# A change to a kernel

A Trainium2 kernel in raw Bass. Each change is traced through the code before it is run; then its result is given, and at the end why.

## The inputs

From the reference program:

~~~python
kernel_name = 'mk_seq_postln_d1_jaxref_r4_0025b4'
~~~

The reference program's inputs, by name, type and shape:

~~~text
L0_attn_tokens: float32 [8, 1024, 256]
L0_attn_qkv_w: float32 [768, 256]
L0_attn_qkv_b: float32 [768]
L0_attn_out_w: float32 [256, 256]
L0_attn_out_b: float32 [256]
L0_ffn_w_gate: float32 [704, 256]
L0_ffn_w_up: float32 [704, 256]
L0_ffn_w_down: float32 [256, 704]
~~~

## The kernel

This version passes the check below. Parts that the changes do not touch are left out, as marked.

~~~python
from contextlib import ExitStack
import concourse.bass as bass
from concourse import mybir
ALU = mybir.AluOpType
ACT = mybir.ActivationFunctionType
AX_X = mybir.AxisListType.X
F32 = mybir.dt.float32
F16 = mybir.dt.float16
BF16 = mybir.dt.bfloat16
F32R = mybir.dt.float32r
P = 128
FP4_BLOCK = 16
BELOW = 1.0 - 2.0 ** -24
STEP_SCALE = 2.0 ** 22
STEP_FLOOR = STEP_SCALE * (1.0 + 2.0 ** -7)
QK_SCALE = 1024.0
LN_EPS = 1e-5
def attention_and_fp4_ffn(nc, x, xT, qkv_wT, qkv_b, out_wT, out_b, gate_up_w, down_w,
                          rope_cos, rope_sin, identity, out):
    D, TOKENS = xT.shape
    HD = 16
    SEQ = rope_cos.shape[1] // HD * P
    H = D // HD
    I = down_w.shape[1]
    DC = D // P
    IC = -(-I // P)
    HALF = I // 2
    KB = SEQ // P
    TILES = TOKENS // P
    PAIRS = H // 2
    GH = 4
    NQ = 512
    QT = NQ // P
    QH = SEQ // NQ
    UNITS = TILES
    GROUPS = H // GH
    assert GROUPS * QH == KB and TOKENS // SEQ * KB == UNITS and KB // QH == QT == GROUPS
    QN = 4 * HD
    NB_I, NB_D = I // FP4_BLOCK, D // FP4_BLOCK
    GU_TILES = 2 * I // P
    W_TILES = GU_TILES + DC
    SM_SCALE = float(HD) ** -0.5 / QK_SCALE ** 2
    K_BASE = H * 4 * HD
    QK_SHIFT = K_BASE + HD
    ATTN = KB
    C0 = ATTN + QT
    C1, CQ, C2, C3, C4 = (C0 + k for k in (1, 2, 3, 4, 5))
    STEPS = UNITS + C4
    W_PLAN = {ATTN: [None, 0]} | {ATTN + k: [2 * k - 1, 2 * k] for k in range(1, W_TILES // 2 + 1)}
    W_LAST = max(W_PLAN)
    assert W_TILES % 2 == 1 and W_LAST < C2
    def item(u, lag, n=UNITS):
        return u - lag if 0 <= u - lag < n else None
    with ExitStack() as ctx:
        def sb(name, shape, dt=F32):
            return ctx.enter_context(nc.sbuf_tensor(name, shape, dt))
        def sem(name):
            return ctx.enter_context(nc.semaphore(name))
        ident = sb("ident", [P, P])
        wqkv_hi, wqkv_lo = sb("wqkv_hi", [P, DC, 3 * D], F32R), sb("wqkv_lo", [P, DC, 3 * D], F32R)
        wout = sb("wout", [P, DC, D])
        wgu_hi = sb("wgu_hi", [P, DC, 2 * I], F32R)
        wgu_lo = sb("wgu_lo", [P, DC, 2 * I], F32R)
        wdn_hi = sb("wdn_hi", [P, IC, D], F32R)
# ... lines 65 to 84 left out
        VROW = H * (HD + 1) + HD - 1
        vbuf = sb("vbuf", [P, 2 * KB, VROW])
        prob = sb("prob", [P, 3, GH, NQ])
        osb = sb("osb", [P, NQ])
# ... lines 89 to 94 left out
        xqT_hi, xqT_lo = sb("xqT_hi", [P, DC, P], F32R), sb("xqT_lo", [P, DC, P], F32R)
        h = sb("h", [P, 2, IC * P])
        hqT_hi, hqT_lo = sb("hqT_hi", [P, IC, P], F32R), sb("hqT_lo", [P, IC, P], F32R)
        y2 = sb("y2", [P, 2, D])
        x_am, x_sc = sb("x_am", [P, NB_D]), sb("x_sc", [P, NB_D])
        x_v, x_e = sb("x_v", [P, D]), sb("x_e", [P, D], BF16)
        h_am, h_sc = sb("h_am", [P, NB_I]), sb("h_sc", [P, NB_I])
        h_v, h_e = sb("h_v", [P, I]), sb("h_e", [P, I], BF16)
        carrier = sb("carrier", [P, 1])
        st1 = sb("st1", [P, 6])
        mv1 = sb("mv1", [P, 2])
        ve1 = sb("ve1", [P, 1])
        rs1 = sb("rs1", [P, 1])
        st2 = sb("st2", [P, 6])
        mv2 = sb("mv2", [P, 2])
        ve2 = sb("ve2", [P, 1])
        rs2 = sb("rs2", [P, 1])
        wqkv_in = prob[:].rearrange("p j h n -> p (j h n)")[:, 0:DC * 3 * D].rearrange("p (c n) -> p c n", c=DC)
        scores = ctx.enter_context(nc.psum_tensor("scores", [P, 2, 2, NQ], F32))
        pv = ctx.enter_context(nc.psum_tensor("pv", [P, NQ], F32))
        bank = [ctx.enter_context(nc.psum_tensor(f"bank{i}", [P, 512], F32)) for i in range(3)]
        BA, BB, BC = bank
        oS = nc.dram_tensor("attn_outT", [TOKENS // SEQ * H * 2 * HD, SEQ], F32).ap()
        rS = nc.dram_tensor("inverse_sums", [TOKENS // SEQ * H, SEQ], F32).ap()
        QUANT = ["reduce", "scale", "inverse", "below", "v", "t", "r", "out"]
        ORDER = {
            "pe_qk": ["qk"], "pe_v": ["v"],
            "pe_sc": [f"s{j}{p}" for j in range(KB) for p in range(2)],
            "pe_pv": [f"o{j}" for j in range(KB)],
            "pe_c1": ["attn_out"], "pe_xT": ["xT"],
            "pe_gate": ["g0", "u0", "g1", "u1"],
            "pe_hT": ["a", "b"], "pe_down": ["down"],
            "pe_wg": ["t"], "pe_wd": ["a", "b"],
            "act_xs": ["hi"], "act_sq": ["square"], "act_qk": ["hi"],
            "act_exp": [f"e{j}{p}" for j in range(KB) for p in range(2)],
            "act_post": ["osb"],
            "act_xe": ["e"], "act_he": ["e"], "act_we": ["e"],
            "act_xqT": ["hi"], "act_gate": ["t0", "t1"], "act_hT": ["a", "b"],
            "act_wg": ["hi"], "act_wd": ["a", "b"],
# ... lines 134 to 147 left out
        S = {name: sem(name) for name in ORDER}
        def wait(eng, name, step, i):
            if 0 <= i:
                eng.wait_ge(S[name], len(ORDER[name]) * i + ORDER[name].index(step) + 1)
# ... lines 152 to 164 left out
        N_LATE = 3
        N_SU_POOL = 3
        N_ORAW = 2 * DC
        def kT_landed(t):
            return d_kT[(t // KB) % 2][t % 2], 16 * (KB // 2 * (t // KB // 2) + t % KB // 2 + 1)
        def qT_landed(t):
            return d_qT[(t // QT) % 3][t % 2], 16 * (QT // 2 * (t // QT // 3) + t % QT // 2 + 1)
        def k_columns(t):
            first = (t // KB) % 2 * PAIRS
            return kT[:, first:first + PAIRS, t % KB * P:(t % KB + 1) * P]
        def q_columns(t):
            first = (t // QT) % 3 * PAIRS
            return qT[:, first:first + PAIRS, t % QT * P:(t % QT + 1) * P]
        def high_slots(t):
            return qk16[:, t % 2, :].rearrange("p (w n) -> p w n", w=2)[:, :, 0:K_BASE]\
                .rearrange("p w (h s d) -> p w h s d", s=4, d=HD)[:, :, :, 0:2, :]
        def sums_rows(dram, a, rows_a_head, row):
            head = (a // KB) * H + a % GROUPS * GH
            col = a // GROUPS % QH * NQ
            first = head * rows_a_head + row
            return dram[first:first + (GH - 1) * rows_a_head + 1:rows_a_head, col:col + NQ]\
                .rearrange("h (i n) -> h i n", n=GH * NQ // P)
        def low_parts(eng, t):
            for which, slots in ((1, slice(0, 4, 3)), (0, slice(2, 4))):
                heads = slice(which * H, (which + 1) * H)
                wait(eng, "act_qk", "hi", t)
                dst = qk16[:, t % 2, which * K_BASE:(which + 1) * K_BASE]\
                    .rearrange("p (h s d) -> p h s d", s=4, d=HD)[:, :, slots, :]
                eng.tensor_tensor(dst, qkn[:, heads, :][:, :, None, :].broadcast_to([P, H, 2, HD]),
                                  high_slots(t)[:, which, :, :, :], ALU.subtract).then_inc(S["lo"], 1)
        def rotate_cosine(eng, t):
            wait(eng, "vec_qk", "qk", t)
            wait(eng, "act_qk", "hi", t - 1)
            wait(eng, "lo", "lo_q", t - 1)
            table = cosb[:, t % KB:t % KB + 1, :].broadcast_to([P, 2 * H, HD])
            eng.tensor_tensor(rot_c[:].rearrange("p (h d) -> p h d", d=HD), qk[:].rearrange("p (h d) -> p h d", d=HD),
                              table, ALU.mult).then_inc(S["rot_c"], 1)
        def rotate(eng, t):
            wait(eng, "rot_c", "rot_c", t)
            wait(eng, "rot_s", "rot_s", t)
            eng.tensor_tensor(rot_c[:], rot_c[:], rot_s[:], ALU.add).then_inc(S["rot"], 1)
        def weight_shape(w):
            return (I, NB_I) if w < DC else (D, NB_D)
        def weights_of(u):
            return W_PLAN.get(u, [None, None])
        def first_half(flat):
            return flat[:].rearrange("p (c n) -> p c n", c=4)
        def second_half(flat):
            return flat[:, 0:(IC - 4) * P].rearrange("p (c n) -> p c n", c=IC - 4)
        def two_chunks(flat):
            return flat[:, 0:D].rearrange("p (c n) -> p c n", c=DC)
        block = ctx.enter_context(nc.Block())
        @block.sync
        def _(sp):
            def load_x(t):
                wait(sp, "vec_xs", "lo", t - 1)
                sp.dma_start(xT_s[:], xT[:, t * P:(t + 1) * P].rearrange("(c p) n -> p c n", p=P)).then_inc(d_xT, 16)
            def transpose(t):
# ... lines 223 to 225 left out
                wait(sp, "act_qk", "hi", t)
                wait(sp, "lo", "lo_k", t)
                if t % KB == 0:
                    wait(sp, "pe_sc", f"s{KB - 1}1", (t // KB - 1) * KB - 1)
                sp.dma_start_transpose(k_columns(t), flat[:, K_BASE:2 * K_BASE]).then_inc(kT_landed(t)[0], 16)
                wait(sp, "lo", "lo_q", t)
                if t % QT == 0:
                    wait(sp, "pe_sc", f"s{KB - 1}1", (t // QT - 2) * GROUPS - 1)
                sp.dma_start_transpose(q_columns(t), flat[:, 0:K_BASE]).then_inc(qT_landed(t)[0], 16)
            def load_weight(w):
                if w is None or w >= W_TILES:
                    return
                if w - 2 >= DC:
                    wait(sp, "pe_wg", "t", w - 2 - DC)
                else:
                    wait(sp, "pe_wd", "b", w - 2)
                rows = down_w[w * P:(w + 1) * P, :] if w < DC else gate_up_w[(w - DC) * P:(w - DC + 1) * P, :]
                sp.dma_start(h[:, w % 2, 0:weight_shape(w)[0]], rows).then_inc(d_w[w % 2], 16)
# ... lines 244 to 246 left out
            for dst, src in ((ident[:], identity), (wout[:], out_wT.rearrange("(c p) n -> p c n", p=P)),
                             (outb[:], out_b.partition_broadcast(P))):
                sp.dma_start(dst, src).then_inc(d_late, 16)
            load_weight(0)
            load_weight(1)
            for u in range(STEPS):
                a = item(u, ATTN + 1)
                if a is not None:
                    wait(sp, "act_post", "osb", a)
                    row = (a // KB * GROUPS + a % GROUPS) * (GH * 2 * HD)
                    col = a // GROUPS % QH * NQ
                    sp.dma_start(oS[row:row + P, col:col + NQ], osb[:]).then_inc(d_osb, 16)
                    sp.wait_ge(d_osb, 16 * (a + 1))
                    if a >= 2:
# ... lines 261 to 273 left out
                if t is not None:
# ... lines 275 to 277 left out
                            sp.wait_ge(d_rsum[i], 16 * (QT // 2) * (t // QT + 1))
                    columns = slice(t % KB * P, (t % KB + 1) * P)
                    values = oS[:, columns].rearrange("(g h r) n -> g h r n", h=PAIRS, r=2 * HD)
                    for c in range(DC):
                        sp.dma_start(oraw[:, c, :], values[t // KB * DC + c, :, 0:HD, :]).then_inc(d_oraw, 16)
                        first = t // KB * H + c * PAIRS
                        inverse = rS[first:first + PAIRS, None, columns].broadcast_to([PAIRS, HD, P])
                        sp.dma_start(osum[:, c, :], inverse).then_inc(d_oraw, 16)
                t = item(u, C1 - 1)
                if t is not None:
                    wait(sp, "vec_c1", "y", t - 1)
                    sp.dma_start(xb[:], x[t * P:(t + 1) * P, :]).then_inc(d_x, 16)
                t = item(u, C4)
                if t is not None:
                    wait(sp, "vec_c4", "out", t)
                    sp.dma_start(out[t * P:(t + 1) * P, :], y2[:, t % 2, :]).then_inc(d_out[t % 2], 16)
            for i in range(2):
                sp.wait_ge(d_out[i], 16 * (TILES // 2))
                sp.wait_ge(d_rsum[i], 16 * (UNITS // 2))
            sp.wait_ge(d_osb, 16 * UNITS)
        @block.tensor
        def _(pe):
            pe.wait_ge(su_vec, 3)
            def score(a, j):
                k_pair = a // KB % 2 * PAIRS + a % GROUPS * 2
                q_pair = a // GROUPS % 3 * PAIRS + a % GROUPS * 2
                if j == 0:
                    for t in (2, 1):
                        pe.wait_ge(*qT_landed((a // GROUPS + 1) * QT - t))
                if a % KB == 0:
                    pe.wait_ge(*kT_landed(a + j))
                for p in range(2):
                    wait(pe, "act_exp", f"e{(j - 1) % KB}{p}", a if j else a - 1)
                    for ab in range(2):
                        rows = slice(ab * QN, (ab + 1) * QN)
                        last = pe.matmul(scores[:, p, ab, :], kT[rows, k_pair + p, j * P:(j + 1) * P],
                                         qT[rows, q_pair + p, :], start=True, stop=True, tile_position=(ab * QN, 0))
                    last.then_inc(S["pe_sc"], 1)
            def output(a, j):
                if j == 0:
                    wait(pe, "act_post", "osb", a - 1)
                if a % KB == 0:
                    wait(pe, "vec_v", "v", a + j)
                wait(pe, "act_exp", f"e{j}1", a)
                for hh in range(GH):
                    r = 2 * HD * hh
                    first = (a % GROUPS * GH + hh) * (HD + 1)
                    values = vbuf[:, a // KB % 2 * KB + j, first:first + 2 * HD]
                    last = pe.matmul(pv[r:r + 2 * HD, :], values, prob[:, (a * KB + j) % 3, hh, :],
                                     start=j == 0, stop=j == KB - 1, tile_position=(0, r))
                last.then_inc(S["pe_pv"], 1)
            def project_parts(out_, lhsT, rhs, cols, chunks, of):
                for c in chunks:
                    for l, w in ((0, 0), (1, 0), (0, 1)):
                        last = pe.matmul(out_, lhsT[l][:, c, :], rhs[w][:, c, cols], start=(c, l, w) == (0, 0, 0),
                                         stop=(c, l, w) == (of - 1, 0, 1))
                return last
            def transposes(out_, src, chunks):
                for k, c in enumerate(chunks):
                    last = pe.transpose(out_[:, k * P:(k + 1) * P], src[:, c * P:(c + 1) * P], ident[:])
                return last
            def gate(t, i):
                if t is None:
                    return
                if i == 0:
                    wait(pe, "vec_xqT", "lo", t)
                    if t == 0:
                        wait(pe, "vec_wg", "lo", GU_TILES - 1)
                        wait(pe, "vec_wd", "b", DC - 1)
                else:
                    wait(pe, "vec_gate", "s0", t)
                project_parts(BB[:, 0:HALF], (xqT_hi, xqT_lo), (wgu_hi, wgu_lo),
                              slice(i * HALF, (i + 1) * HALF), range(DC), DC).then_inc(S["pe_gate"], 1)
            def up(t, i):
                if t is None:
                    return
                if i == 0:
                    wait(pe, "vec_c4", "y", t - 2)
                else:
                    wait(pe, "vec_gate", "h0", t)
                project_parts(BC[:, 0:HALF], (xqT_hi, xqT_lo), (wgu_hi, wgu_lo),
                              slice(I + i * HALF, I + (i + 1) * HALF), range(DC), DC).then_inc(S["pe_gate"], 1)
            def h_transposes(t, tb, part):
                if t is None:
                    return
                src = h[:, t % 2, :]
                if part == 0:
                    wait(pe, "vec_hq", "out", t)
                    wait(pe, "vec_v", "v", UNITS - 1 if tb is None else tb)
                    transposes(BA, src, range(4)).then_inc(S["pe_hT"], 1)
                else:
                    wait(pe, "vec_hT", "a", t)
                    transposes(BA, src, range(4, IC)).then_inc(S["pe_hT"], 1)
            def down(t, part):
                if t is None:
                    return
                if part == 0:
                    wait(pe, "vec_hT", "a", t)
                    wait(pe, "vec_gate", "h1", min(t + 1, TILES - 1))
                    if t == 0:
                        wait(pe, "vec_wd", "b", DC - 1)
                if part == 1:
                    wait(pe, "vec_hT", "b", t)
                last = project_parts(BC[:, 0:D], (hqT_hi, hqT_lo), (wdn_hi, wdn_lo), slice(0, D),
                                     ((0,), (1, 2, 3), (4, 5))[part], IC)
                if part == 2:
                    last.then_inc(S["pe_down"], 1)
            def attention_projection(t):
                if t is None:
                    return
                wait(pe, "vec_c0", "onT", t)
                wait(pe, "vec_gate", "s1", t - 2)
                if t == 0:
                    wait(pe, "vec_wd", "b", DC - 1)
                for c in range(DC):
                    last = pe.matmul(BB[:, 0:D], onT[:, c, :], wout[:, c, :], start=c == 0, stop=c == DC - 1)
                last.then_inc(S["pe_c1"], 1)
            def x_transposes(t):
                if t is None:
                    return
                wait(pe, "vec_xq", "out", t)
                wait(pe, "vec_c1", "y", min(t + 1, TILES - 1))
                transposes(BB, x_v, range(DC)).then_inc(S["pe_xT"], 1)
            def qk_projection(t, t3):
                if t is None:
                    return
                wait(pe, "vec_xs", "lo", t)
                wait(pe, "vec_v", "v", t - 1)
                if t3 is not None:
                    wait(pe, "vec_hT", "b", t3)
                project_parts(BA[:, 0:2 * D], (xT_hi, xT_lo), (wqkv_hi, wqkv_lo), slice(0, 2 * D), range(DC), DC)\
                    .then_inc(S["pe_qk"], 1)
            def v_projection(t):
                if t is None:
                    return
                wait(pe, "vec_qk", "qk", t)
                project_parts(BA[:, 0:D], (xT_hi, xT_lo), (wqkv_hi, wqkv_lo), slice(2 * D, 3 * D), range(DC), DC)\
                    .then_inc(S["pe_v"], 1)
            def weight_transposes(w):
                if w is None:
                    return
                wait(pe, "vec_w", "out", w)
                if w < DC:
                    wait(pe, "vec_wd", "b", w - 1)
                    transposes(BB, h[:, w % 2, :], range(4)).then_inc(S["pe_wd"], 1)
                    transposes(BC, h[:, w % 2, :], range(4, IC)).then_inc(S["pe_wd"], 1)
                else:
                    wait(pe, "vec_wd", "b", DC - 1)
                    wait(pe, "vec_wg", "lo", w - DC - 1)
                    transposes(BC, h[:, w % 2, :], range(DC)).then_inc(S["pe_wg"], 1)
            for u in range(STEPS):
                ta, tb, a, ap = item(u, 0), item(u, 1), item(u, ATTN), item(u, ATTN + 1)
                t1, tq, t2, t3 = item(u, C1), item(u, CQ), item(u, C2), item(u, C3)
                weights, earlier = weights_of(u), weights_of(u - 1)
                if u == ATTN:
                    pe.wait_ge(d_late, 16 * N_LATE)
                for m in range(KB // 2):
                    if a is not None:
                        score(a, 2 * m)
                    if m == 0 and ap is not None:
                        output(ap, KB - 2)
                        output(ap, KB - 1)
                    if m > 0 and a is not None:
                        output(a, 2 * m - 2)
                        output(a, 2 * m - 1)
                    if a is not None:
                        score(a, 2 * m + 1)
                    if m == 0:
                        gate(t2, 0)
                        h_transposes(t3, tb, 0)
                        up(t2, 0)
                        if u - 1 != W_LAST:
                            weight_transposes(earlier[1])
# ... lines 451 to 467 left out
        def _(act):
# ... lines 469 to 471 left out
            act.wait_ge(d_wqkv, 16 * DC)
            act.activation(wqkv_hi[:], wqkv_in, ACT.Copy).then_inc(su_act, 1)
            def exps(a, j):
                if a is None:
                    return
                wait(act, "pe_pv", f"o{(j - 3) % KB}", a if j >= 3 else a - 1)
                for p in range(2):
                    wait(act, "pe_sc", f"s{j}{p}", a)
                    act.activation(prob[:, (a * KB + j) % 3, 2 * p:2 * p + 2, :], scores[:, p, :, :], ACT.Exp,
                                   scale=SM_SCALE).then_inc(S["act_exp"], 1)
            def x_high(t):
                if t is None:
                    return
                act.wait_ge(d_xT, 16 * (t + 1))
                wait(act, "pe_v", "v", t - 1)
                act.activation(xT_hi[:], xT_s[:], ACT.Copy).then_inc(S["act_xs"], 1)
            def square(t):
                if t is None:
                    return
                wait(act, "vec_qk", "qk", t)
                wait(act, "rot", "rot", t - 1)
                act.activation(sq, qk[:].rearrange("p (h d) -> p h d", d=HD), ACT.Square)\
                   .then_inc(S["act_sq"], 1)
            def qk_high(t):
                if t is None:
                    return
                wait(act, "vec_norm", "norm", t)
                if t >= 2:
                    act.wait_ge(*kT_landed(t - 2))
                    act.wait_ge(*qT_landed(t - 2))
                src = rot_c[:].rearrange("p (w h d) -> p w h d", w=2, d=HD)[:, :, :, None, :].broadcast_to([P, 2, H, 2, HD])
                act.activation(high_slots(t), src, ACT.Copy).then_inc(S["act_qk"], 1)
            def attention_sums(a):
                if a is None:
                    return
                wait(act, "pe_pv", f"o{KB - 1}", a)
                if a > 0:
                    act.wait_ge(d_osb, 16 * a)
                act.activation(osb[:], pv[:], ACT.Copy).then_inc(S["act_post"], 1)
            def tanh(t, i):
                if t is None:
                    return
                wait(act, "pe_gate", f"g{i}", t)
                wait(act, "pe_hT", "b", t - 2)
                act.activation(h[:, t % 2, i * HALF:(i + 1) * HALF], BB[:, 0:HALF], ACT.Tanh, scale=0.5)\
                   .then_inc(S["act_gate"], 1)
            def steps_of(t, v, e, quant, name):
                if t is None:
                    return
                wait(act, quant, "v", t)
                act.activation(e, v, ACT.Abs, scale=STEP_SCALE).then_inc(S[name], 1)
            def xq_high(t):
                if t is None:
                    return
                wait(act, "pe_xT", "xT", t)
                wait(act, "pe_gate", "u1", t - 1)
                act.activation(xqT_hi[:], two_chunks(BB), ACT.Copy).then_inc(S["act_xqT"], 1)
            def h_high(t, part):
                if t is None:
                    return
                if part == 0:
                    wait(act, "pe_hT", "a", t)
                    wait(act, "pe_down", "down", t - 1)
                    act.activation(hqT_hi[:, 0:4, :], first_half(BA), ACT.Copy).then_inc(S["act_hT"], 1)
                else:
                    wait(act, "pe_hT", "b", t)
                    act.activation(hqT_hi[:, 4:IC, :], second_half(BA), ACT.Copy).then_inc(S["act_hT"], 1)
            def weight_steps(w):
                if w is None:
                    return
                n = weight_shape(w)[0]
                steps_of(w, h_v[:, 0:n], h_e[:, 0:n], "vec_w", "act_we")
            def weight_high(w):
                if w is None:
                    return
                if w < DC:
                    columns = slice(w * P, (w + 1) * P)
                    wait(act, "pe_wd", "a", w)
                    act.activation(wdn_hi[:, 0:4, columns], first_half(BB), ACT.Copy).then_inc(S["act_wd"], 1)
                    wait(act, "pe_wd", "b", w)
                    act.activation(wdn_hi[:, 4:IC, columns], second_half(BC), ACT.Copy).then_inc(S["act_wd"], 1)
                else:
                    columns = slice((w - DC) * P, (w - DC + 1) * P)
                    wait(act, "pe_wg", "t", w - DC)
                    act.activation(wgu_hi[:, :, columns], two_chunks(BC), ACT.Copy).then_inc(S["act_wg"], 1)
            for u in range(STEPS):
                ta, tb, a, ap = item(u, 0), item(u, 1), item(u, ATTN), item(u, ATTN + 1)
                tq, t2, t3 = item(u, CQ), item(u, C2), item(u, C3)
                weights, earlier = weights_of(u), weights_of(u - 1)
                if u < ATTN:
                    x_high(ta)
                    qk_high(item(u, 2))
                    square(ta)
                    continue
                if u == ATTN:
                    qk_high(item(u, 2))
                exps(a, 0)
                attention_sums(ap)
                exps(a, 1)
                tanh(t2, 0)
                h_high(t3, 0)
                weight_steps(weights[0])
                exps(a, 2)
                x_high(ta)
                steps_of(tq, x_v[:], x_e[:], "vec_xq", "act_xe")
                if u - 1 != W_LAST:
                    weight_high(earlier[1])
# ... lines 579 to 594 left out
        def _(dve):
            def quantize(src, dst, nb, floor, scratch, name, t, waits_e, waits_v, *part):
                am, sc, v, e = scratch
                n = nb * FP4_BLOCK
# ... lines 599 to 623 left out
            for i in range(2):
                dve.memset(h[:, i, I:IC * P], 0.0).then_inc(su_vec, 1)
            dve.wait_ge(d_wqkv, 16 * DC)
            dve.wait_ge(su_act, 1)
            dve.tensor_tensor(wqkv_lo[:], wqkv_in, wqkv_hi[:], ALU.subtract).then_inc(su_vec, 1)
            dve.wait_ge(d_bias, 16)
            dve.wait_ge(d_table, 32)
            dve.wait_ge(su_vec, 3)
            dve.wait_ge(su_pool, N_SU_POOL)
            def split_x(t):
                if t is None:
                    return
                wait(dve, "act_xs", "hi", t)
                wait(dve, "pe_v", "v", t - 1)
                dve.tensor_tensor(xT_lo[:], xT_s[:], xT_hi[:], ALU.subtract).then_inc(S["vec_xs"], 1)
            def add_qk_bias(t):
                if t is None:
                    return
                wait(dve, "pe_qk", "qk", t)
                wait(dve, "rot_c", "rot_c", t - 1)
                wait(dve, "rot_s", "rot_s", t - 1)
                wait(dve, "act_sq", "square", t - 1)
                dve.tensor_tensor(qk[:], BA[:, 0:2 * D], qkvb[:, 0:2 * D], ALU.add).then_inc(S["vec_qk"], 1)
            def add_v_bias(t):
                if t is None:
                    return
                wait(dve, "pe_v", "v", t)
                if t >= 2 * KB:
                    wait(dve, "pe_pv", f"o{KB - 1}", (t - 2 * KB) // KB * KB + KB - 1)
                heads = lambda ap: ap.rearrange("p (h d) -> p h d", h=H)
                row = heads(vbuf[:, t % (2 * KB), 0:H * (HD + 1)])[:, :, 0:HD]
                dve.tensor_tensor(row, heads(BA[:, 0:D]), heads(qkvb[:, 2 * D:3 * D]), ALU.add)\
                   .then_inc(S["vec_v"], 1)
            def rotate_sine(t):
                if t is None:
                    return
                wait(dve, "vec_qk", "qk", t)
                wait(dve, "ssq", "ssq", t)
                swapped = qk[:].rearrange("p (h d e) -> p h d e", d=HD // 2, e=2)[:, :, :, ::-1]
                table = sinb[:, t % KB:t % KB + 1, :].rearrange("p o (d e) -> p o d e", e=2)\
                    .broadcast_to([P, 2 * H, HD // 2, 2])
                dve.tensor_tensor(rot_s[:].rearrange("p (h d e) -> p h d e", d=HD // 2, e=2), swapped,
                                  table, ALU.mult).then_inc(S["rot_s"], 1)
            def squared_norms(t):
                if t is None:
                    return
                wait(dve, "act_sq", "square", t)
                wait(dve, "pool_rn", "clamp", t - 1)
                dve.tensor_reduce(ssq[:], sq, AX_X, ALU.add).then_inc(S["ssq"], 1)
            def normalise(t):
                if t is None:
                    return
                wait(dve, "rot", "rot", t)
                wait(dve, "pool_rn", "rnorm", t)
                dve.tensor_tensor(qkn, qkn,
                                  rnorm[:, t % 2, :, None].broadcast_to([P, 2 * H, HD]), ALU.mult)\
                   .then_inc(S["vec_norm"], 1)
            def invert_sums(a):
                if a is None:
                    return
                dve.wait_ge(d_sums[a % 2], 16 * (a // 2 + 1))
                dve.reciprocal(sums[:, a % 2, :], sums[:, a % 2, :]).then_inc(S["vec_sums"], 1)
            def divide(t):
                if t is None:
                    return
                dve.wait_ge(d_oraw, 16 * N_ORAW * (t + 1))
                wait(dve, "pe_c1", "attn_out", t - 1)
                dve.tensor_tensor(onT[:], oraw[:], osum[:], ALU.mult).then_inc(S["vec_c0"], 1)
            def attention_residual(t, *part):
                if t is None:
                    return
                row = x1[:, t % 4, :]
                if 0 in part:
                    wait(dve, "pe_c1", "attn_out", t)
                    wait(dve, "pool_xb", "xb", t)
                    wait(dve, "vec_c4", "y", t - 4)
                    dve.tensor_tensor(row, BB[:, 0:D], xb[:], ALU.add).then_inc(S["vec_c1"], 1)
                if 1 in part:
                    wait(dve, "vec_c1", "y", t)
                    dve.bn_stats(st1[:], row).then_inc(S["vec_c1"], 1)
                if 2 in part:
                    wait(dve, "vec_c1", "stats", t)
                    wait(dve, "vec_xn", "norm", t - 1)
                    dve.memset(carrier[:], 0.0)
                    dve.bn_aggr(mv1[:], st1[:]).then_inc(S["vec_c1"], 1)
            def first_norm(t):
                if t is None:
                    return
                row = x1[:, t % 4, :]
                wait(dve, "pool_c1", "rstd", t)
                dve.tensor_scalar(row, row, mv1[:, 0:1], rs1[:], ALU.subtract, ALU.mult).then_inc(S["vec_xn"], 1)
            def quantize_x1(t, *part):
                if t is None:
                    return
                if 0 in part:
                    wait(dve, "vec_xn", "norm", t)
                quantize(x1[:, t % 4, :], x_v[:], NB_D, 1e-12, (x_am, x_sc, x_v, x_e), "vec_xq", t,
                         lambda: wait(dve, "act_xe", "e", t), lambda: wait(dve, "pe_xT", "xT", t - 1), *part)
            def xqT_parts(t):
                if t is None:
                    return
                wait(dve, "act_xqT", "hi", t)
                wait(dve, "pe_gate", "u1", t - 1)
                dve.tensor_tensor(xqT_lo[:], two_chunks(BB), xqT_hi[:], ALU.subtract).then_inc(S["vec_xqT"], 1)
            def gated(t, i, part):
                if t is None:
                    return
                row = h[:, t % 2, i * HALF:(i + 1) * HALF]
                if part == 0:
                    wait(dve, "act_gate", f"t{i}", t)
                    dve.scalar_tensor_tensor(row, row, 1.0, BB[:, 0:HALF], ALU.add, ALU.mult)\
                       .then_inc(S["vec_gate"], 1)
                else:
                    wait(dve, "pe_gate", f"u{i}", t)
                    wait(dve, "vec_gate", f"s{i}", t)
                    dve.tensor_tensor(row, row, BC[:, 0:HALF], ALU.mult).then_inc(S["vec_gate"], 1)
            def quantize_h(t, *part):
                if t is None:
                    return
                row = h[:, t % 2, 0:I]
                if 0 in part:
                    wait(dve, "vec_gate", "h1", t)
                quantize(row, row, NB_I, 2e-12, (h_am, h_sc, h_v, h_e), "vec_hq", t,
                         lambda: wait(dve, "act_he", "e", t), lambda: None, *part)
            def hqT_parts(t, part):
                if t is None:
                    return
                if part == 0:
                    wait(dve, "act_hT", "a", t)
                    wait(dve, "pe_down", "down", t - 1)
                    dve.tensor_tensor(hqT_lo[:, 0:4, :], first_half(BA), hqT_hi[:, 0:4, :], ALU.subtract)\
                       .then_inc(S["vec_hT"], 1)
                else:
                    wait(dve, "act_hT", "b", t)
                    dve.tensor_tensor(hqT_lo[:, 4:IC, :], second_half(BA), hqT_hi[:, 4:IC, :], ALU.subtract)\
                       .then_inc(S["vec_hT"], 1)
            def ffn_residual(t, *part):
                if t is None:
                    return
                row = y2[:, t % 2, :]
                if 0 in part:
                    wait(dve, "pe_down", "down", t)
                    wait(dve, "vec_xn", "norm", t)
                    if t >= 2:
                        dve.wait_ge(d_out[t % 2], 16 * (t // 2))
                    dve.scalar_tensor_tensor(row, BC[:, 0:D], 0.5, x1[:, t % 4, :], ALU.mult, ALU.add)\
                       .then_inc(S["vec_c4"], 1)
                if 1 in part:
                    wait(dve, "vec_c4", "y", t)
                    dve.bn_stats(st2[:], row).then_inc(S["vec_c4"], 1)
                if 2 in part:
                    wait(dve, "vec_c4", "stats", t)
                    dve.memset(carrier[:], 0.0)
                    dve.bn_aggr(mv2[:], st2[:]).then_inc(S["vec_c4"], 1)
            def second_norm(t):
                if t is None:
                    return
                row = y2[:, t % 2, :]
                wait(dve, "pool_c4", "rstd", t)
                dve.tensor_scalar(row, row, mv2[:, 0:1], rs2[:], ALU.subtract, ALU.mult).then_inc(S["vec_c4"], 1)
            def weight_quantize(w, *part):
                if w is None:
                    return
                nb = weight_shape(w)[1]
                row = h[:, w % 2, 0:nb * FP4_BLOCK]
                if 0 in part:
                    dve.wait_ge(d_w[w % 2], 16 * (w // 2 + 1))
                    wait(dve, "vec_w", "out", w - 1)
                quantize(row, row, nb, 1e-12, (h_am, h_sc, h_v, h_e), "vec_w", w,
                         lambda: wait(dve, "act_we", "e", w), lambda: None, *part)
            def weight_low(w):
                if w is None:
                    return
                if w < DC:
                    columns = slice(w * P, (w + 1) * P)
                    wait(dve, "act_wd", "a", w)
                    dve.tensor_tensor(wdn_lo[:, 0:4, columns], first_half(BB), wdn_hi[:, 0:4, columns],
                                      ALU.subtract).then_inc(S["vec_wd"], 1)
                    wait(dve, "act_wd", "b", w)
                    dve.tensor_tensor(wdn_lo[:, 4:IC, columns], second_half(BC), wdn_hi[:, 4:IC, columns],
                                      ALU.subtract).then_inc(S["vec_wd"], 1)
                else:
                    columns = slice((w - DC) * P, (w - DC + 1) * P)
# ... lines 807 to 809 left out
            for u in range(STEPS):
                ta, tb = item(u, 0), item(u, 1)
                before = item(u, 2)
                if u < ATTN:
                    normalise(before)
                    rotate_sine(tb)
                    split_x(ta)
                    if before is not None:
                        low_parts(dve, before)
                    if tb is not None:
                        rotate_cosine(dve, tb)
                        rotate(dve, tb)
                    add_v_bias(tb)
                    add_qk_bias(ta)
                    squared_norms(ta)
                    continue
                a, t0, t1, tq = item(u, ATTN + 1), item(u, C0), item(u, C1), item(u, CQ)
                t2, t3, t4 = item(u, C2), item(u, C3), item(u, C4)
                weights, earlier = weights_of(u), weights_of(u - 1)
                if u > ATTN:
                    squared_norms(tb)
                else:
                    normalise(before)
                    rotate_sine(tb)
                    low_parts(dve, before)
                    rotate_cosine(dve, tb)
                    rotate(dve, tb)
                first_norm(tq)
                if u > ATTN:
                    rotate_sine(tb)
                quantize_x1(tq, 0)
                add_v_bias(tb)
                weight_quantize(weights[0], *range(5))
# ... lines 843 to 884 left out
        def _(pool):
# ... lines 886 to 889 left out
            def inverse_norms(t):
                wait(pool, "ssq", "ssq", t)
                wait(pool, "pool_rn", "rnorm", t - 1)
                pool.tensor_scalar(ssqc[:], ssq[:], 1e-24, None, ALU.max).then_inc(S["pool_rn"], 1)
                wait(pool, "pool_rn", "clamp", t)
                wait(pool, "vec_norm", "norm", t - 2)
                pool.tensor_tensor(rnorm[:, t % 2, :], ssqc[:], mhalf[:].broadcast_to([P, 2 * H]), ALU.pow)\
                    .then_inc(S["pool_rn"], 1)
            def bias_x(t):
                if t is None:
                    return
                pool.wait_ge(d_x, 16 * (t + 1))
                pool.tensor_tensor(xb[:], xb[:], outb[:], ALU.add).then_inc(S["pool_xb"], 1)
            def inverse_deviation(t, after, name, read, mv, ve, rs, part):
                if t is None:
                    return
                if part == 0:
                    wait(pool, after, "aggr", t)
                    pool.tensor_tensor(ve[:], mv[:, 1:2], epsb[:], ALU.add).then_inc(S[name], 1)
                else:
                    wait(pool, name, "veps", t)
                    wait(pool, *read, t - 1)
                    pool.tensor_tensor(rs[:], ve[:], mhalf[:, 0:1], ALU.pow).then_inc(S[name], 1)
            for u in range(STEPS):
                ta, tb = item(u, 0), item(u, 1)
                tx, t1, t4 = item(u, C1 - 1), item(u, C1), item(u, C4)
                first = ("vec_c1", "pool_c1", ("vec_xn", "norm"), mv1, ve1, rs1)
                second = ("vec_c4", "pool_c4", ("vec_c4", "out"), mv2, ve2, rs2)
                if u == C1 - 1:
                    pool.wait_ge(d_late, 16 * N_LATE)
                if u < ATTN:
                    inverse_norms(ta)
                    continue
                if u > ATTN and tb is not None:
                    rotate_cosine(pool, tb)
                    inverse_norms(tb)
                    rotate(pool, tb)
                    low_parts(pool, tb)
                inverse_deviation(t4, *second, 0)
                inverse_deviation(t4, *second, 1)
                inverse_deviation(t1, *first, 0)
                inverse_deviation(t1, *first, 1)
                bias_x(tx)
def kernel(L0_attn_tokens, L0_attn_qkv_w, L0_attn_qkv_b, L0_attn_out_w, L0_attn_out_b,
           L0_ffn_w_gate, L0_ffn_w_up, L0_ffn_w_down):
# ... lines 935 to 937 left out
    B, SEQ, D = L0_attn_tokens.shape
    HD = 16
# ... lines 940 to 944 left out
    def by_partition(table):
        return table.reshape(SEQ // P, P, HD).transpose(1, 0, 2).reshape(P, SEQ // P * HD)
# ... lines 947 to 960 left out
    args = [nc.dram_tensor(f"in_{n}", a.shape, mybir.dt.from_np(a.dtype), kind="ExternalInput").ap()
            for n, a in arrays.items()]
    res = nc.dram_tensor("out", (B * SEQ, D), F32, kind="ExternalOutput").ap()
# ... lines 964 to 967 left out
~~~

## The check

Each version is built for the chip and then run in the instruction-level simulator with its race detector on. The run must end, and the outputs must be finite and agree with the reference within bounds. A version can fail by a data race, a semaphore race, a deadlock, NaN or inf, wrong values, a read of memory that it has not written, or a refusal by the build. The simulator fills memory that was never written with NaN and refuses most reads of bytes that still belong to an earlier tile.

## Change 1, to the kernel above

~~~diff
--- before.py
+++ after.py
@@ -45,7 +45,8 @@
     ATTN = KB
     C0 = ATTN + QT
     C1, CQ, C2, C3, C4 = (C0 + k for k in (1, 2, 3, 4, 5))
-    STEPS = UNITS + C4
+    TAIL = UNITS + ATTN
+    STEPS = UNITS + C3
     W_PLAN = {ATTN: [None, 0]} | {ATTN + k: [2 * k - 1, 2 * k] for k in range(1, W_TILES // 2 + 1)}
     W_LAST = max(W_PLAN)
     assert W_TILES % 2 == 1 and W_LAST < C2
@@ -114,6 +115,12 @@
         pv = ctx.enter_context(nc.psum_tensor("pv", [P, NQ], F32))
         bank = [ctx.enter_context(nc.psum_tensor(f"bank{i}", [P, 512], F32)) for i in range(3)]
         BA, BB, BC = bank
+        def tail_unit(t, lag):
+            return t is not None and t + lag >= TAIL
+        def gate_bank(t, i):
+            return (scores[:, i, 0, 0:HALF], scores[:, i, 1, 0:HALF]) if tail_unit(t, C2) else (BB[:, 0:HALF], BC[:, 0:HALF])
+        def hT_bank(t, part):
+            return pv if part == 1 and tail_unit(t, C3) else BA
         oS = nc.dram_tensor("attn_outT", [TOKENS // SEQ * H * 2 * HD, SEQ], F32).ap()
         rS = nc.dram_tensor("inverse_sums", [TOKENS // SEQ * H, SEQ], F32).ap()
         QUANT = ["reduce", "scale", "inverse", "below", "v", "t", "r", "out"]
@@ -287,8 +294,9 @@
                 if t is not None:
                     wait(sp, "vec_c1", "y", t - 1)
                     sp.dma_start(xb[:], x[t * P:(t + 1) * P, :]).then_inc(d_x, 16)
-                t = item(u, C4)
-                if t is not None:
+                for t in (item(u, C4) if u <= TAIL else None, item(u, C3) if u >= TAIL else None):
+                    if t is None:
+                        continue
                     wait(sp, "vec_c4", "out", t)
                     sp.dma_start(out[t * P:(t + 1) * P, :], y2[:, t % 2, :]).then_inc(d_out[t % 2], 16)
             for i in range(2):
@@ -344,18 +352,23 @@
                     if t == 0:
                         wait(pe, "vec_wg", "lo", GU_TILES - 1)
                         wait(pe, "vec_wd", "b", DC - 1)
-                else:
+                if tail_unit(t, C2):
+                    wait(pe, "act_exp", f"e{KB - 1}{i}", UNITS - 1)
+                    wait(pe, "vec_gate", f"s{i}", t - 1)
+                elif i == 1:
                     wait(pe, "vec_gate", "s0", t)
-                project_parts(BB[:, 0:HALF], (xqT_hi, xqT_lo), (wgu_hi, wgu_lo),
+                project_parts(gate_bank(t, i)[0], (xqT_hi, xqT_lo), (wgu_hi, wgu_lo),
                               slice(i * HALF, (i + 1) * HALF), range(DC), DC).then_inc(S["pe_gate"], 1)
             def up(t, i):
                 if t is None:
                     return
-                if i == 0:
+                if tail_unit(t, C2):
+                    wait(pe, "vec_gate", f"h{i}", t - 1)
+                elif i == 0:
                     wait(pe, "vec_c4", "y", t - 2)
                 else:
                     wait(pe, "vec_gate", "h0", t)
-                project_parts(BC[:, 0:HALF], (xqT_hi, xqT_lo), (wgu_hi, wgu_lo),
+                project_parts(gate_bank(t, i)[1], (xqT_hi, xqT_lo), (wgu_hi, wgu_lo),
                               slice(I + i * HALF, I + (i + 1) * HALF), range(DC), DC).then_inc(S["pe_gate"], 1)
             def h_transposes(t, tb, part):
                 if t is None:
@@ -364,16 +377,25 @@
                 if part == 0:
                     wait(pe, "vec_hq", "out", t)
                     wait(pe, "vec_v", "v", UNITS - 1 if tb is None else tb)
+                    wait(pe, "vec_hT", "b", t - 1)
                     transposes(BA, src, range(4)).then_inc(S["pe_hT"], 1)
                 else:
-                    wait(pe, "vec_hT", "a", t)
-                    transposes(BA, src, range(4, IC)).then_inc(S["pe_hT"], 1)
+                    if tail_unit(t, C3):
+                        wait(pe, "act_post", "osb", UNITS - 1)
+                        wait(pe, "vec_hT", "b", t - 1)
+                    else:
+                        wait(pe, "vec_hT", "a", t)
+                    transposes(hT_bank(t, part), src, range(4, IC)).then_inc(S["pe_hT"], 1)
             def down(t, part):
                 if t is None:
                     return
                 if part == 0:
                     wait(pe, "vec_hT", "a", t)
-                    wait(pe, "vec_gate", "h1", min(t + 1, TILES - 1))
+                    if tail_unit(t, C3):
+                        wait(pe, "vec_gate", "h1", TAIL - C2 - 1)
+                        wait(pe, "vec_c4", "y", t - 1)
+                    else:
+                        wait(pe, "vec_gate", "h1", min(t + 1, TILES - 1))
                     if t == 0:
                         wait(pe, "vec_wd", "b", DC - 1)
                 if part == 1:
@@ -386,7 +408,9 @@
                 if t is None:
                     return
                 wait(pe, "vec_c0", "onT", t)
-                wait(pe, "vec_gate", "s1", t - 2)
+                wait(pe, "vec_gate", "s1", min(t - 2, TAIL - C2 - 1))
+                if tail_unit(t, C1):
+                    wait(pe, "vec_xqT", "lo", t - 2)
                 if t == 0:
                     wait(pe, "vec_wd", "b", DC - 1)
                 for c in range(DC):
@@ -431,6 +455,22 @@
                 weights, earlier = weights_of(u), weights_of(u - 1)
                 if u == ATTN:
                     pe.wait_ge(d_late, 16 * N_LATE)
+                if u >= TAIL:
+                    if ap is not None:
+                        output(ap, KB - 2)
+                        output(ap, KB - 1)
+                    gate(t2, 0)
+                    up(t2, 0)
+                    h_transposes(t3, None, 0)
+                    h_transposes(t3, None, 1)
+                    gate(t2, 1)
+                    up(t2, 1)
+                    down(t3, 0)
+                    down(t3, 1)
+                    down(t3, 2)
+                    attention_projection(t1)
+                    x_transposes(tq)
+                    continue
                 for m in range(KB // 2):
                     if a is not None:
                         score(a, 2 * m)
@@ -513,7 +553,7 @@
                     return
                 wait(act, "pe_gate", f"g{i}", t)
                 wait(act, "pe_hT", "b", t - 2)
-                act.activation(h[:, t % 2, i * HALF:(i + 1) * HALF], BB[:, 0:HALF], ACT.Tanh, scale=0.5)\
+                act.activation(h[:, t % 2, i * HALF:(i + 1) * HALF], gate_bank(t, i)[0], ACT.Tanh, scale=0.5)\
                    .then_inc(S["act_gate"], 1)
             def steps_of(t, v, e, quant, name):
                 if t is None:
@@ -535,7 +575,8 @@
                     act.activation(hqT_hi[:, 0:4, :], first_half(BA), ACT.Copy).then_inc(S["act_hT"], 1)
                 else:
                     wait(act, "pe_hT", "b", t)
-                    act.activation(hqT_hi[:, 4:IC, :], second_half(BA), ACT.Copy).then_inc(S["act_hT"], 1)
+                    wait(act, "pe_down", "down", t - 1)
+                    act.activation(hqT_hi[:, 4:IC, :], second_half(hT_bank(t, part)), ACT.Copy).then_inc(S["act_hT"], 1)
             def weight_steps(w):
                 if w is None:
                     return
@@ -562,6 +603,16 @@
                     x_high(ta)
                     qk_high(item(u, 2))
                     square(ta)
+                    continue
+                if u >= TAIL:
+                    attention_sums(ap)
+                    tanh(t2, 0)
+                    h_high(t3, 0)
+                    h_high(t3, 1)
+                    steps_of(tq, x_v[:], x_e[:], "vec_xq", "act_xe")
+                    tanh(t2, 1)
+                    steps_of(t2, h_v[:], h_e[:], "vec_hq", "act_he")
+                    xq_high(tq)
                     continue
                 if u == ATTN:
                     qk_high(item(u, 2))
@@ -731,12 +782,12 @@
                 row = h[:, t % 2, i * HALF:(i + 1) * HALF]
                 if part == 0:
                     wait(dve, "act_gate", f"t{i}", t)
-                    dve.scalar_tensor_tensor(row, row, 1.0, BB[:, 0:HALF], ALU.add, ALU.mult)\
+                    dve.scalar_tensor_tensor(row, row, 1.0, gate_bank(t, i)[0], ALU.add, ALU.mult)\
                        .then_inc(S["vec_gate"], 1)
                 else:
                     wait(dve, "pe_gate", f"u{i}", t)
                     wait(dve, "vec_gate", f"s{i}", t)
-                    dve.tensor_tensor(row, row, BC[:, 0:HALF], ALU.mult).then_inc(S["vec_gate"], 1)
+                    dve.tensor_tensor(row, row, gate_bank(t, i)[1], ALU.mult).then_inc(S["vec_gate"], 1)
             def quantize_h(t, *part):
                 if t is None:
                     return
@@ -755,7 +806,7 @@
                        .then_inc(S["vec_hT"], 1)
                 else:
                     wait(dve, "act_hT", "b", t)
-                    dve.tensor_tensor(hqT_lo[:, 4:IC, :], second_half(BA), hqT_hi[:, 4:IC, :], ALU.subtract)\
+                    dve.tensor_tensor(hqT_lo[:, 4:IC, :], second_half(hT_bank(t, part)), hqT_hi[:, 4:IC, :], ALU.subtract)\
                        .then_inc(S["vec_hT"], 1)
             def ffn_residual(t, *part):
                 if t is None:
@@ -826,6 +877,30 @@
                 a, t0, t1, tq = item(u, ATTN + 1), item(u, C0), item(u, C1), item(u, CQ)
                 t2, t3, t4 = item(u, C2), item(u, C3), item(u, C4)
                 weights, earlier = weights_of(u), weights_of(u - 1)
+                if u >= TAIL:
+                    if u == TAIL:
+                        ffn_residual(t4, 0, 1, 2)
+                    first_norm(tq)
+                    quantize_x1(tq, *range(5))
+                    gated(t2, 0, 0)
+                    gated(t2, 0, 1)
+                    hqT_parts(t3, 0)
+                    hqT_parts(t3, 1)
+                    quantize_x1(tq, 5, 6, 7)
+                    gated(t2, 1, 0)
+                    gated(t2, 1, 1)
+                    quantize_h(t2, *range(5))
+                    invert_sums(a)
+                    if u == TAIL:
+                        second_norm(t4)
+                    ffn_residual(t3, 0, 1, 2)
+                    attention_residual(t1, 0, 1, 2)
+                    quantize_h(t2, 5, 6)
+                    xqT_parts(tq)
+                    quantize_h(t2, 7)
+                    second_norm(t3)
+                    divide(t0)
+                    continue
                 if u > ATTN:
                     squared_norms(tb)
                 else:
@@ -917,6 +992,14 @@
                 second = ("vec_c4", "pool_c4", ("vec_c4", "out"), mv2, ve2, rs2)
                 if u == C1 - 1:
                     pool.wait_ge(d_late, 16 * N_LATE)
+                if u >= TAIL:
+                    for t in (t4 if u == TAIL else None, item(u, C3)):
+                        inverse_deviation(t, *second, 0)
+                        inverse_deviation(t, *second, 1)
+                    inverse_deviation(t1, *first, 0)
+                    inverse_deviation(t1, *first, 1)
+                    bias_x(tx)
+                    continue
                 if u < ATTN:
                     inverse_norms(ta)
                     continue
~~~

### Trace

1. The hunks, in order.
 - Constants: TAIL = UNITS+ATTN, and STEPS shrinks from UNITS+C4 to UNITS+C3.
 - Helpers: `gate_bank` moves gate/up results to `scores[:, i, 0/1]`. `hT_bank` moves the second h transposes to `pv`.
 - sync: the output store uses lag C4 up to TAIL and lag C3 from TAIL.
 - `gate`, `up`: new banks and new waits on act_exp and vec_gate.
 - `h_transposes`: extra vec_hT wait, pv, act_post wait.
 - `down`: h1 clamp and vec_c4 wait.
 - `attention_projection`: clamped s1, added vec_xqT wait.
 - Tail branches on PE, ACT, DVE and Pool, each ending in `continue`. Readers take the helper banks. `h_high` part 1 gains a pe_down wait.

2. Constants. GH = QT = 4, so GROUPS = 4, H = 16, D = 256, DC = 2. C0..C4 = KB+4, +5, (CQ +6), +7, +8, +9. At u = TAIL: ap = UNITS-1, t0 = UNITS-4, t1 = UNITS-5, tq = UNITS-6, t2 = UNITS-7, t3 = UNITS-8, t4 = UNITS-9. The last step is TAIL+7, where t3 = UNITS-1. `tail_unit(t, C2)` begins at UNITS-7 and `tail_unit(t, C3)` at UNITS-8. Both match the tiles handled at TAIL, so writers and readers agree on banks at the boundary. TAIL-C2-1 = UNITS-8, the last tile with its gate in BB.

3. Is any output tile dropped or doubled? Pre-tail steps finish t4 up to UNITS-10. TAIL finishes UNITS-9 through t4, then UNITS-8 through t3. TAIL+1..TAIL+7 finish UNITS-7..UNITS-1. The sync tuple gives the same order. On DVE at TAIL the order is `ffn_residual(t4)`, `second_norm(t4)`, `ffn_residual(t3)`, `second_norm(t3)`, so vec_c4 increments stay in tile order. The final d_out counts are still reached.

4. Scores reuse. `gate(UNITS-7, 0)` waits `e{KB-1}0` of UNITS-1, and `exps` for p = 0 reads both `scores[:, 0, :, :]` banks. For i = 1 the wait is `e{KB-1}1`. `up` follows its gate on PE, so it inherits this. Next tile: gate waits `s{i}` of t-1. That DVE read came after `act_gate t{i}`, so the ACT tanh read is covered too. `up` waits `h{i}` of t-1. Each [P,512] fp32 slice is one 2 KiB bank, so tanh on scores[i,0] beside PE writing scores[i,1] is a different bank. Could HALF overflow a bank? The original BB[:, 0:HALF] has the same 512-column limit.

5. pv reuse. At TAIL, PE writes pv with `output(ap, KB-2)` and `output(ap, KB-1)`. ACT copies it in `attention_sums(ap)` and increments act_post. `h_transposes(t3, None, 1)` waits act_post osb UNITS-1 before writing. Later tiles wait `vec_hT b` of t-1, which follows `act_hT b`. Both readers are finished. Dropping the `vec_hT a` wait is sound because part 1 no longer writes BA. BA part 0 now waits `vec_hT b` of t-1, and b comes after a in count. That wait also runs in the main loop: step u waits for an increment that `down(t-1, 1)` already waited for on PE. No new block arises.

6. hqT buffers. Could ACT part 1 overwrite hqT_hi while `down(t-1)` reads it? `wait(act, "pe_down", "down", t - 1)` closes that. DVE part 1 waits act_hT b, which sits behind it.

7. BC. `down(UNITS-8)` waits h1 of UNITS-8, the last reader of BC as an up bank, and y of UNITS-9, the last reader of the previous down result. For UNITS-7 onwards, y of t-1 suffices because up has left BC.

8. BB. `attention_projection(UNITS-5)` waits s1 of UNITS-8 through the clamp, and vec_xqT lo of UNITS-7, the x transpose made at TAIL-1. Then `x_transposes(UNITS-6)` waits y of UNITS-5. At TAIL+1, the projection of UNITS-4 waits xqT of UNITS-6. At TAIL+5 there is no projection, and `x_transposes(UNITS-1)` must not overwrite UNITS-2's data. The covering wait is in `gate(UNITS-2, 0)` on PE that same step: `wait(pe, "vec_xqT", "lo", t)` with t = UNITS-2. Covered.

9. xqT operands. `xq_high(tq)` and `xqT_parts(tq)` wait u1 of tq-1 = t2, whose four groups are issued earlier in the step. The pe_gate order is g0, u0, g1, u1 in the tail, as ORDER says. The vec_gate list is left out. The waits on s0, h0, s1, h1 fit the issue order gated(0,0), (0,1), (1,0), (1,1).

10. Deadlock walk at a middle tail step.
 - PE: gate0 needs the previous step only; up0 the same; hT a and b need vec_hq out t3 from the previous step; gate1 and up1 the same.
 - ACT: tanh 0, h_high a, b, then `steps_of(tq)`, which needs vec_xq v. DVE gives v first, after `first_norm`, whose rstd Pool finished one step earlier.
 - DVE: gated 0 and hqT a, b are fed by ACT before `steps_of`. Parts 5-7 need act_xe, then gated 1.
 - PE `down` needs vec_hT b, already given, so `ffn_residual(t3)` proceeds. The projection then gives `attention_residual(t1)`, then x_transposes, ACT xq_high (after `steps_of(t2)`, whose v was produced before ffn_residual), and xqT_parts. No cycle.

11. Pool waits aggr t3, rstd t3, aggr t1, rstd t1, bias. DVE issues the t3 residual before the t1 residual, and `second_norm(t3)` needs only the second rstd. At TAIL, rs2 for t3 waits `vec_c4 out` of t4, which DVE issues before `ffn_residual(t3)`. mv2 is overwritten only after DVE has waited `stats t3`, a count above `out t4`. ve2 is rewritten after aggr t3, behind DVE's wait for rstd t4.

12. sync. The store of t3 now waits for work nearer the end of DVE's step. Everything DVE needs in that step (oraw for `divide(t0)`, xb for t0) is issued earlier in sync's body. The xb wait is y of t1, which no store blocks. `ffn_residual(t3)` waits the store of t3-2, made a step earlier. `divide(UNITS-4)` needs the sums of UNITS-1; `invert_sums(a)` precedes it on DVE. The exact rS lines are left out.

13. x1 has four slots. `attention_residual(t1)` writes t1%4 while t3 = t1-3 and tq = t1-1 are live, which are distinct slots. Its wait is y of t1-4 = t4, already issued. y2 alternates on t%2 with d_out. The tanh write to h[t2%2] waits pe_hT b of t2-2, one step earlier. h_e and x_e are rewritten only after the v step of the new tile, which follows the previous tile's last part.

14. Work dropped by `continue`. At u ≥ TAIL, ta, tb and the item at lag 2 are None, and weights end at ATTN+W_TILES//2 < C2. What remains is attention outputs, sums and the FFN stages, all present. Whether the hidden main body leaves some part of a tile for the following step cannot be seen; the printed calls show each quantity keyed to its own lag.

15. Weighing. The riskiest access is the last BB overwrite at TAIL+5, closed by gate's vec_xqT wait. Next is pv, closed by the act_post wait. No printed fault stands. The residual risk lies in the hidden stage order and sync lines. The forecast is a pass.

Verdict before the run: it passes the check (chance of passing: 84 in 100).

### Result

The version passed the check. It also gave the right result on a Trainium2 chip.

## Why change 1 passed

A near version deadlocked:

~~~text
DeadlockException: Deadlock detected!
simulate(): machine quiescent with 13 timeline(s) still parked — deadlock:
  Core 0: DVE waits for an instruction of its own.
  Core 0: DVE is stuck at I-23939 (BNStats, kernel.py:824): vec_c4 (Sem139) is 224 and must be >= 225. DVE I-23939 (BNStats, kernel.py:824) would add 1, but DVE is stuck at it; 31 more instructions would add to it.
  Core 0: PE is stuck at I-12503 (Matmult, kernel.py:345): vec_c1 (Sem132) is 177 and must be >= 178. DVE I-23946 (TensorTensor, kernel.py:751) would add 1, but comes 4 instructions after I-23939, where DVE is stuck; 14 more instructions would add to it.
[cut]
~~~

From that version to this one:

~~~diff
--- before.py
+++ after.py
@@ -892,8 +892,8 @@
                     quantize_h(t2, *range(5))
                     invert_sums(a)
+                    if u == TAIL:
+                        second_norm(t4)
                     ffn_residual(t3, 0, 1, 2)
                     attention_residual(t1, 0, 1, 2)
-                    if u == TAIL:
-                        second_norm(t4)
                     quantize_h(t2, 5, 6)
                     xqT_parts(tq)
~~~

The easiest place to break was the first tail step, where DVE finishes two tiles. `vec_c4` is one counter for all tiles. Its count fits four increments a tile, in the order y, stats, aggr, out, and `wait` asks for a total that assumes every earlier tile is complete. The rule comes from the code's `wait` helper. The line that keeps the order is `second_norm(t4)` under `if u == TAIL:`, placed before `ffn_residual(t3, 0, 1, 2)`.

The near version puts it after `attention_residual(t1, 0, 1, 2)`. BNStats stuck at 224 with need 225 fits t3 = 56, since 4·56 + 1 = 225, and so UNITS = 64 and t4 = 55. By then 55·4 = 220 increments come from tiles 0 to 54, three from tile 55, and one from tile 56's y: 224. The missing one is tile 55's out, which stands behind the blocked BNStats on the same engine. The message says so: DVE waits for an instruction of its own.

PE's need of 178 on `vec_c1` is 3·59 + 1, tile 59's y at three increments a tile. `x_transposes` of tile 58 waits for it, and DVE would produce it four instructions after the block. PE is therefore a follower.

The trace in hindsight. The forecast was right. Step 3 decided it: it set out the order `second_norm(t4)`, then `ffn_residual(t3)`, and concluded that the increments "stay in tile order". Step 11 supported it with the Pool waits, though its list is loose: `inverse_deviation` waits for aggr, veps and the previous tile's read of rs, and rstd is what it adds, not what it waits for. That slip changes nothing.
Step 12 has two false details. "xb for t0" is not what DVE needs in that step: `attention_residual(t1, 0, 1, 2)` uses xb of t1, loaded a step before. The store of t3-2 is "made a step earlier" only at TAIL and TAIL+1; from TAIL+2 on it is two steps earlier. Neither opens a hazard.
Steps 12, 14 and 15 left hidden sync lines and the hidden main body open; the pass settles those doubts for this run.

To carry over. When a drain step handles two tiles that share one cumulative semaphore, check that every increment of the older tile is issued before the first same-engine wait on the newer tile's count.
